# A change to a kernel

A Trainium2 kernel in Tile for eight cores. Each change is traced through the code before it is run; then its result is given, and at the end why.

## The inputs

From the reference program:

~~~python
kernel_name = 'mk_adaln_ffn_d2_seqx_r8_3965dc'
~~~

The reference program's inputs, by name, type and shape, before any split over the cores:

~~~text
x: bfloat16 [8, 128, 128]
cond_8: bfloat16 [8, 8]
L0_cond_W_base: bfloat16 [128, 128]
L0_cond_b_base: bfloat16 [128]
L0_cond_As: bfloat16 [8, 16, 128]
L0_cond_Bs: bfloat16 [8, 128, 16]
L0_ffn_router_w: bfloat16 [8, 128]
L0_ffn_w1: bfloat16 [8, 512, 128]
L0_ffn_b1: bfloat16 [8, 512]
L0_ffn_w2: bfloat16 [8, 128, 512]
L0_ffn_b2: bfloat16 [8, 128]
L1_cond_W_up: bfloat16 [8, 256, 128]
L1_cond_b_up: bfloat16 [8, 256]
L1_cond_W_gate: bfloat16 [8, 256, 128]
L1_cond_b_gate: bfloat16 [8, 256]
L1_cond_W_down: bfloat16 [8, 128, 256]
L1_cond_b_down: bfloat16 [8, 128]
L1_ffn_Wg: bfloat16 [128, 8]
L1_ffn_W1: bfloat16 [8, 128, 512]
L1_ffn_b1: bfloat16 [8, 512]
L1_ffn_W2: bfloat16 [8, 512, 128]
L1_ffn_b2: bfloat16 [8, 128]
~~~

## The kernel

This version passes the check below.

~~~python
import concourse.bass as bass
from concourse import mybir
from concourse.masks import make_identity
A = mybir.ActivationFunctionType
O = mybir.AluOpType
E = mybir.EngineType
BF = mybir.dt.bfloat16
F32 = mybir.dt.float32
ALL8 = ("core_a", "core_b", "hbm")
GROUPS = [list(range(8))]
def input_shard_spec():
    return {"x": (ALL8, None, None), "cond_8": (ALL8, None)}
def kernel(tc, ins, outs):
    nc = tc.nc
    out = outs[0]
    ins = {k: v[tuple(slice(None) for _ in v.shape)] for k, v in ins.items()}
    with tc.sbuf_pool(name="sb", bufs=1) as P, tc.psum_pool(name="ps", bufs=1) as Q:
        def sb(name, shape, dt=BF):
            return P.tile(shape, dt, name=name)
        def ps(name, shape, bank, dt=F32):
            return Q.tile(shape, dt, name=name, offset=2048 * bank)
        x_tc = sb("x_tc", [128, 128])
        wbase = sb("wbase", [128, 128])
        as_n = sb("as_n", [128, 128])
        bs_n = sb("bs_n", [128, 8, 16])
        w_er = sb("w_er", [128, 1])
        condr = sb("condr", [1, 8])
        padA = sb("padA", [128, 896])
        rw_n, b1r, b2r, bbase = padA[:, 0:128], padA[:, 128:640], padA[:, 640:768], padA[:, 768:896]
        padB = sb("padB", [128, 1280])
        B1r, B2r, bd_r = padB[:, 0:512], padB[:, 512:640], padB[:, 640:768]
        bu_r, bg_r = padB[:, 768:1024], padB[:, 1024:1280]
        w1n = [sb(f"w1n{e}", [128, 4, 128]) for e in range(8)]
        w2n = [sb(f"w2n{e}", [128, 512]) for e in range(8)]
        wu_n = sb("wu_n", [128, 2, 128])
        wg_n = sb("wg_n", [128, 2, 128])
        wd_n = sb("wd_n", [128, 256])
        wgs = sb("wgs", [128, 8])
        W1 = [sb(f"W1_{q}", [128, 2, 512]) for q in range(4)]
        W2 = [sb(f"W2_{q}", [128, 2, 4, 128]) for q in range(4)]
        idf = sb("idf", [128, 128], F32)
        idb = sb("idb", [128, 128])
        sel = sb("sel", [128, 8, 128])
        ones = sb("ones", [128, 128])
        LT = sb("LT", [128, 128])
        LA = sb("LA", [128, 8, 128])
        wdg = sb("wdg", [128, 2, 128], F32)
        wgd = sb("wgd", [128, 128])
        gbp = sb("gbp", [128, 128])
        warm = sb("warm", [128, 128])
        bsT = sb("bsT", [128, 128])
        weh = sb("weh", [128, 128])
        wel = sb("wel", [128, 128])
        xT = sb("xT", [128, 128])
        xch = sb("xch", [128, 128])
        xcl = sb("xcl", [128, 128])
        rwT = sb("rwT", [128, 8])
        b1c = sb("b1c", [128, 4, 8], F32)
        wT = [sb(f"wT{e}", [128, 8, 128]) for e in range(8)]
        acc = sb("acc", [128, 128], F32)
        g = sb("g", [128, 8], F32)
        gT = sb("gT", [128, 128])
        x1h = sb("x1h", [128, 128])
        x1l = sb("x1l", [128, 128])
        wuT = sb("wuT", [128, 6, 128])
        bdc = sb("bdc", [128, 1])
        hb = [sb(f"h{i}", [128, 4, 128]) for i in range(3)]
        cmax = sb("cmax", [1, 8], F32)
        cidx = sb("cidx", [1, 8], mybir.dt.uint32)
        lg = sb("lg", [128, 8], F32)
        m8 = sb("m8", [128, 8], F32)
        th = sb("th", [128, 8], F32)
        ee = sb("ee", [128, 8], F32)
        zz = sb("zz", [128, 4], F32)
        sil = sb("sil", [128, 2, 128], F32)
        hid = sb("hid", [128, 2, 128], F32)
        hidb = sb("hidb", [128, 2, 128])
        xc1 = sb("xc1", [128, 128])
        sc = sb("sc", [128, 8], F32)
        nsc = sb("nsc", [128, 8], F32)
        G = sb("G", [128, 8], F32)
        cnt = sb("cnt", [128, 8, 2], F32)
        cn2 = sb("cn2", [128, 8], F32)
        gm = sb("gm", [128, 8], F32)
        ob = sb("ob", [128, 128])
        every = sb("every", [128, 8, 128])
        jv = [sb(f"jv{i}", [128, 512]) for i in range(2)]
        ja = [sb(f"ja{i}", [128, 512]) for i in range(2)]
        dummy_bank = [None]
        def dummies(n, bank):
            if n:
                d = ps("dum", [128, 128], bank)
                for _ in range(n):
                    nc.tensor.matmul(d[:], lhsT=warm[:], rhs=warm[:], start=True, stop=True)
        with tc.manual_schedule():
            nc.vector.memset(warm[:], 0.0)
            nc.vector.memset(padA[:].bitcast(F32), 0.0)
            make_identity(nc, idf[:])
            nc.gpsimd.memset(padB[:].bitcast(F32), 0.0)
            nc.vector.memset(ones[:].bitcast(F32), 0.0)
            nc.vector.memset(ones[0:1], 1.0)
            nc.scalar.preload_act_table_set("silu_and_others")
            nc.sync.dma_start(out=x_tc[:], in_=ins["x"][0])
            nc.scalar.dma_start(out=bs_n[:], in_=ins["L0_cond_Bs"].rearrange("e o r -> o e r"))
            nc.sync.dma_start(out=wbase[:], in_=ins["L0_cond_W_base"])
            nc.scalar.dma_start(out=w_er[:], in_=ins["cond_8"][0].unsqueeze(1).to_broadcast([8, 16]))
            nc.sync.dma_start(out=as_n[:], in_=ins["L0_cond_As"].rearrange("e r c -> (e r) c"))
            nc.scalar.dma_start(out=condr[:], in_=ins["cond_8"])
            nc.gpsimd.dma_start(out=rw_n[0:8], in_=ins["L0_ffn_router_w"])
            nc.gpsimd.dma_start(out=b1r[0:8], in_=ins["L0_ffn_b1"])
            nc.gpsimd.dma_start(out=bbase[0:1], in_=ins["L0_cond_b_base"].unsqueeze(0))
            nc.gpsimd.dma_start(out=b2r[0:8], in_=ins["L0_ffn_b2"])
            for e in range(8):
                nc.sync.dma_start(out=w1n[e][:], in_=ins["L0_ffn_w1"][e].rearrange("(p j) c -> p j c", j=4))
                nc.sync.dma_start(out=w2n[e][:], in_=ins["L0_ffn_w2"][e])
            nc.vector.tensor_copy(idb[:], idf[:])
            nc.vector.max(cmax[:], condr[:])
            nc.vector.max_index(cidx[:], cmax[:], condr[:])
            ei = nc.sync.value_load(cidx[0:1, 0:1], min_val=0, max_val=7)
            nc.sync.dma_start(out=wu_n[:], in_=ins["L1_cond_W_up"][bass.ds(ei, 1)].rearrange("a (p j) d -> p (a j) d", j=2))
            nc.sync.dma_start(out=wg_n[:], in_=ins["L1_cond_W_gate"][bass.ds(ei, 1)].rearrange("a (p j) d -> p (a j) d", j=2))
            nc.sync.dma_start(out=wd_n[:], in_=ins["L1_cond_W_down"][bass.ds(ei, 1)].rearrange("a d h -> d (a h)"))
            nc.sync.dma_start(out=wgs[:], in_=ins["L1_ffn_Wg"])
            nc.sync.dma_start(out=bu_r[0:1], in_=ins["L1_cond_b_up"][bass.ds(ei, 1)])
            nc.sync.dma_start(out=bg_r[0:1], in_=ins["L1_cond_b_gate"][bass.ds(ei, 1)])
            nc.sync.dma_start(out=bd_r[0:1], in_=ins["L1_cond_b_down"][bass.ds(ei, 1)])
            nc.sync.dma_start(out=B1r[0:8], in_=ins["L1_ffn_b1"])
            nc.sync.dma_start(out=B2r[0:8], in_=ins["L1_ffn_b2"])
            for q in range(4):
                nc.sync.dma_start(out=W1[q][:], in_=ins["L1_ffn_W1"][2 * q:2 * q + 2].rearrange("e h f -> h e f"))
                nc.sync.dma_start(out=W2[q][:], in_=ins["L1_ffn_W2"][2 * q:2 * q + 2].rearrange("e (p j) h -> p e j h", j=4))
            nc.gpsimd.memset(gbp[:].bitcast(F32), 0.0)
            nc.gpsimd.memset(LT[:].bitcast(F32), 0.0)
            nc.gpsimd.memset(LA[64:128].bitcast(F32), 0.0)
            nc.gpsimd.memset(wdg[:], 0.0)
            nc.gpsimd.memset(wgd[:].bitcast(F32), 0.0)
            nc.gpsimd.memset(sel[:].bitcast(F32), 0.0)
            nc.gpsimd.tensor_copy(sel[0:8], idf[0:8, 0:8].unsqueeze(2).to_broadcast([8, 8, 128]))
            nc.gpsimd.tensor_copy(sel[32:40], idf[32:40, 32:40].unsqueeze(2).to_broadcast([8, 8, 128]))
            nc.gpsimd.tensor_copy(wgd[:, 0:8], wgs[:])
            nc.gpsimd.tensor_copy(wgd[:, 32:40], wgs[:])
            dummies(24, 5)
            pt = ps("pt", [128, 1024], 0, BF)
            nc.tensor.transpose(pt[:, 128:256], x_tc[:], idb[:])
            nc.tensor.transpose(pt[:, 0:128], bs_n[:].rearrange("o e r -> o (e r)"), idb[:])
            nc.vector.tensor_scalar(bsT[:], pt[:, 0:128], w_er[:, 0:1], 2.0, O.mult, O.mult)
            nc.vector.tensor_copy(xT[:], pt[:, 128:256])
            pw = ps("pw", [128, 128], 6)
            nc.tensor.matmul(pw[:], lhsT=wbase[:], rhs=idb[:], start=True, stop=False)
            dummies(2, 5)
            nc.tensor.matmul(pw[:], lhsT=as_n[:], rhs=bsT[:], start=False, stop=True)
            pr = ps("pr", [128, 40], 4, BF)
            nc.tensor.transpose(pr[:, 0:8], rw_n, idb[:, 0:8])
            for j in range(4):
                nc.tensor.transpose(pr[:, 8 + 8 * j:16 + 8 * j], b1r[:, j::4], idb[:, 0:8])
            nc.scalar.activation(weh[:], pw[:], A.Copy)
            nc.vector.tensor_tensor(wel[:], pw[:], weh[:], O.subtract)
            nc.vector.tensor_copy(rwT[:], pr[:, 0:8])
            nc.vector.tensor_copy(b1c[:], pr[:, 8:40].rearrange("p (j e) -> p j e", j=4))
            def transp(e):
                t = ps(f"t{e}", [128, 8, 128], e % 2, BF)
                for j in range(4):
                    nc.tensor.transpose(t[:, j], w1n[e][:, j], idb[:])
                for j in range(4):
                    nc.tensor.transpose(t[:, 4 + j], w2n[e][:, j::4], idb[:])
                nc.vector.tensor_copy(wT[e][:], t[:])
            def up(e):
                u = ps(f"u{e}", [128, 4, 128], 2 + e % 2)
                h = hb[e % 3]
                for j in range(4):
                    nc.tensor.matmul(u[:, j], lhsT=wT[e][:, j], rhs=xch[:], start=True, stop=True)
                for j in range(4):
                    if e == 7 and j % 2 == 1:
                        nc.vector.tensor_scalar(h[:, j], u[:, j], b1c[:, j, e:e + 1], 0.0, O.add, O.max)
                    else:
                        nc.scalar.activation(h[:, j], u[:, j], A.Relu, bias=b1c[:, j, e:e + 1])
            def down(e):
                y = ps(f"y{e}", [128, 128], 4 + e % 2)
                h = hb[e % 3]
                for j in range(4):
                    nc.tensor.matmul(y[:], lhsT=h[:, j], rhs=wT[e][:, 4 + j], start=(j == 0), stop=(j == 3))
                return y
            def comb(e, y):
                nc.vector.scalar_tensor_tensor(acc[:], y[:], g[:, e:e + 1], acc[:], O.mult, O.add)
            px = ps("px", [128, 128], 7)
            nc.tensor.matmul(px[:], lhsT=bbase, rhs=ones[:], start=True, stop=False)
            nc.tensor.matmul(px[:], lhsT=weh[:], rhs=xT[:], start=False, stop=False)
            nc.tensor.matmul(px[:], lhsT=wel[:], rhs=xT[:], start=False, stop=True)
            nc.scalar.activation(xch[:], px[:], A.Copy)
            nc.vector.tensor_tensor(xcl[:], px[:], xch[:], O.subtract)
            transp(0)
            pl = ps("pl", [128, 8], 6)
            nc.tensor.matmul(pl[:], lhsT=xch[:], rhs=rwT[:], start=True, stop=False)
            nc.tensor.matmul(pl[:], lhsT=xcl[:], rhs=rwT[:], start=False, stop=True)
            nc.vector.tensor_copy(lg[:], pl[:])
            nc.vector.max(m8[:], lg[:])
            nc.vector.tensor_scalar(ee[:], lg[:], m8[:, 0:1], None, O.subtract)
            nc.scalar.activation(th[:], ee[:], A.Tanh, scale=0.5)
            transp(1)
            up(0)
            nc.vector.tensor_scalar(ee[:], th[:], -1.0, 1.0, O.mult, O.add)
            nc.vector.reciprocal(ee[:], ee[:])
            nc.vector.scalar_tensor_tensor(ee[:], th[:], 1.0, ee[:], O.add, O.mult, accum_out=zz[:, 0:1])
            nc.vector.scalar_tensor_tensor(ee[:], lg[:], m8[:, 1:2], ee[:], O.is_ge, O.mult, accum_out=zz[:, 1:2])
            transp(2)
            nc.vector.scalar_tensor_tensor(zz[:, 2:3], zz[:, 0:1], 1e-9, zz[:, 1:2], O.mult, O.add)
            nc.vector.reciprocal(zz[:, 3:4], zz[:, 2:3])
            nc.vector.tensor_scalar(g[:], ee[:], zz[:, 3:4], None, O.mult)
            nc.vector.tensor_scalar(gbp[:, 0:8], ee[:], zz[:, 3:4], None, O.mult)
            up(1)
            ys = {0: down(0)}
            transp(3)
            pg = ps("pg", [128, 128], 6, BF)
            nc.tensor.transpose(pg[:], gbp[:], idb[:])
            nc.vector.tensor_copy(gT[:], pg[:])
            pa = ps("pa", [128, 128], 7)
            nc.tensor.matmul(pa[:], lhsT=idb[:], rhs=x_tc[:], start=True, stop=False)
            up(2)
            nc.tensor.matmul(pa[:], lhsT=gT[:], rhs=b2r, start=False, stop=True)
            nc.vector.tensor_copy(acc[:], pa[:])
            for e in range(1, 8):
                if e + 3 < 8:
                    transp(e + 3)
                comb(e - 1, ys[e - 1])
                if e == 5:
                    t = ps("tc1", [128, 6, 128], 0, BF)
                    for j in range(2):
                        nc.tensor.transpose(t[:, j], wu_n[:, j], idb[:])
                        nc.tensor.transpose(t[:, 2 + j], wg_n[:, j], idb[:])
                        nc.tensor.transpose(t[:, 4 + j], wd_n[:, j::2], idb[:])
                    nc.vector.tensor_copy(wuT[:], t[:])
                    pd = ps("pd", [128, 3, 8], 6)
                    for j in range(2):
                        nc.tensor.matmul(pd[:, j], lhsT=wd_n[:, j::2], rhs=wgs[:], start=True, stop=True)
                    nc.tensor.matmul(pd[:, 2, 0:1], lhsT=bd_r, rhs=ones[:, 0:1], start=True, stop=True)
                    nc.vector.tensor_copy(wdg[:, :, 0:8], pd[:, 0:2])
                    nc.vector.tensor_copy(wdg[:, :, 32:40], pd[:, 0:2])
                    nc.vector.tensor_copy(bdc[:], pd[:, 2, 0:1])
                if e + 2 < 8:
                    up(e + 2)
                ys[e] = down(e)
            pu = ps("pu", [128, 2, 512], 0)
            pgt = ps("pgt", [128, 2, 512], 2)
            for j in range(2):
                nc.tensor.matmul(pu[:, j, 0:128], lhsT=bu_r[:, j::2], rhs=ones[:], start=True, stop=False)
                nc.tensor.matmul(pgt[:, j, 0:128], lhsT=bg_r[:, j::2], rhs=ones[:], start=True, stop=False)
            comb(7, ys[7])
            px1 = ps("px1", [128, 128], 6)
            dummies(4, 7)
            nc.tensor.transpose(px1[:], acc[:], idf[:])
            nc.scalar.activation(x1h[:], px1[:], A.Copy)
            nc.vector.tensor_tensor(x1l[:], px1[:], x1h[:], O.subtract)
            dummies(5, 7)
            for src, last in ((x1h, False), (x1l, True)):
                for j in range(2):
                    nc.tensor.matmul(pu[:, j, 0:128], lhsT=wuT[:, j], rhs=src[:], start=False, stop=last)
                for j in range(2):
                    nc.tensor.matmul(pgt[:, j, 0:128], lhsT=wuT[:, 2 + j], rhs=src[:], start=False, stop=last)
            nc.scalar.activation(sil[:], pu[:, :, 0:128], A.Silu)
            nc.scalar.preload_act_table_set("gelu_and_others")
            nc.vector.tensor_tensor(hid[:], sil[:], pgt[:, :, 0:128], O.mult)
            nc.vector.tensor_copy(hidb[:], hid[:])
            pS = ps("pS", [128, 128], 4)
            nc.tensor.matmul(pS[:], lhsT=wgd[:], rhs=bdc[:, 0:1].to_broadcast([128, 128]), start=True, stop=False)
            pc = ps("pc", [128, 128], 5)
            nc.tensor.matmul(pc[:], lhsT=bd_r, rhs=ones[:], start=True, stop=False)
            dummies(9, 7)
            for j in range(2):
                nc.tensor.matmul(pS[:], lhsT=wdg[:, j], rhs=hid[:, j], start=False, stop=(j == 1))
            for j in range(2):
                nc.tensor.matmul(pc[:], lhsT=wuT[:, 4 + j], rhs=hidb[:, j], start=False, stop=(j == 1))
            nc.vector.tensor_copy(LT[0:40], pS[0:40])
            nc.vector.tensor_tensor(LT[32:40], pS[32:40], LT[32:40], O.subtract)
            with tc.collective(replica_groups=GROUPS, shared_outs=[LA[0:64]], sems=1) as cc:
                (recv,) = cc.sems
                cc.remote_dma_broadcast_einops(LA[0:64], LT[0:64], remote_sem=recv, repeat="R p f -> S p R f")
                cc.wait_inc(recv, 16, acquire=[LA[0:64]])
            nc.scalar.activation(xc1[:], pc[:], A.Copy)
            po = ps("po", [128, 8], 7)
            dummies(4, 6)
            nc.tensor.matmul(po[:], lhsT=LT[:], rhs=sel[:, :, 0], start=True, stop=True)
            nc.vector.tensor_copy(sc[:], po[:])
            nc.vector.tensor_scalar(nsc[:], po[:], -1.0, None, O.mult)
            nc.scalar.activation(G[:], sc[:], A.Tanh, scale=0.5)
            nc.vector.tensor_scalar(G[:], G[:], 0.5, 0.5, O.mult, O.add)
            yb = [ps(f"yb{i}", [128, 4, 128], 6 + i) for i in range(2)]
            def up1(e):
                u = ps(f"v{e}", [128, 4, 128], 4 + e % 2)
                w = W1[e // 2][:, e % 2]
                for j in range(4):
                    nc.tensor.matmul(u[:, j], lhsT=B1r[:, j::4], rhs=sel[:, e], start=True, stop=False)
                    nc.tensor.matmul(u[:, j], lhsT=w[:, j::4], rhs=xc1[:], start=False, stop=True)
                nc.scalar.activation(hb[e % 3][:], u[:], A.Gelu)
            def down1(e):
                y = yb[e // 4][:, e % 4]
                w = W2[e // 2][:, e % 2]
                nc.tensor.matmul(y, lhsT=sel[:, e], rhs=B2r, start=True, stop=False)
                for j in range(4):
                    nc.tensor.matmul(y, lhsT=hb[e % 3][:, j], rhs=w[:, j], start=False, stop=(j == 3))
            def fill(e, k):
                bank = (0 if e % 2 == 0 else 2) + k
                r = ps(f"r{e}_{k}", [128, 512], bank)
                nc.tensor.matmul(r[:], lhsT=sel[:, e], rhs=LA[:, 4 * k:4 * k + 4].rearrange("p r t -> p (r t)"), start=True, stop=True)
                if e % 2 == 0:
                    nc.vector.tensor_scalar(jv[k][:], r[:], sc[:, e:e + 1], 0.0, O.is_gt, O.add, accum_out=cnt[:, e, k:k + 1])
                else:
                    nc.scalar.activation(ja[k][:], r[:], A.Sign, bias=nsc[:, e:e + 1], accum_out=cnt[:, e, k:k + 1])
            def mask(e):
                thr = 255.5 if e % 2 == 0 else -512.0
                nc.vector.tensor_tensor(cn2[:, e:e + 1], cnt[:, e, 0:1], cnt[:, e, 1:2], O.add)
                nc.vector.scalar_tensor_tensor(gm[:, e:e + 1], cn2[:, e:e + 1], thr, G[:, e:e + 1], O.is_lt, O.mult)
            def comb1(e, last=False):
                nc.vector.scalar_tensor_tensor((ob if last else acc)[:], yb[e // 4][:, e % 4], gm[:, e:e + 1], acc[:], O.mult, O.add)
            up1(0)
            for e in range(1, 5):
                up1(e)
                down1(e - 1)
            fill(0, 0)
            fill(0, 1)
            up1(5)
            down1(4)
            fill(2, 0)
            fill(1, 0)
            fill(2, 1)
            fill(1, 1)
            up1(6)
            down1(5)
            mask(0)
            comb1(0)
            fill(4, 0)
            fill(3, 0)
            fill(4, 1)
            fill(3, 1)
            mask(2)
            comb1(2)
            up1(7)
            down1(6)
            mask(1)
            comb1(1)
            down1(7)
            fill(6, 0)
            fill(5, 0)
            fill(6, 1)
            fill(5, 1)
            mask(4)
            comb1(4)
            mask(3)
            comb1(3)
            fill(7, 0)
            fill(7, 1)
            mask(6)
            comb1(6)
            mask(5)
            comb1(5)
            mask(7)
            comb1(7, last=True)
            with tc.collective(replica_groups=GROUPS, shared_outs=[every[:]], sems=1) as cc:
                (recv,) = cc.sems
                cc.remote_dma_broadcast_einops(every[:], ob[:], remote_sem=recv, repeat="R p f -> S p R f")
                cc.wait_inc(recv, 16, acquire=[every[:]])
            nc.sync.dma_start(out=out.rearrange("r p f -> p r f"), in_=every[:])
~~~

## The check

Each version is built for the chip and then run in the instruction-level simulator with its race detector on. The run must end, and the outputs must be finite and agree with the reference within bounds. A version can fail by a data race, a semaphore race, a deadlock, NaN or inf, wrong values, a read of memory that it has not written, or a refusal by the build. The simulator fills memory that was never written with NaN and refuses most reads of bytes that still belong to an earlier tile. Tile gives a tile its slot at its first write; tiles of one tag take their slots in the order in which the code first writes them, while other ready work may be reordered; a deadlock over slots is found when the kernel is built.

## Change 1, to the kernel above

~~~diff
--- before.py
+++ after.py
@@ -27,9 +27,9 @@
         condr = sb("condr", [1, 8])
         padA = sb("padA", [128, 896])
         rw_n, b1r, b2r, bbase = padA[:, 0:128], padA[:, 128:640], padA[:, 640:768], padA[:, 768:896]
-        padB = sb("padB", [128, 1280])
-        B1r, B2r, bd_r = padB[:, 0:512], padB[:, 512:640], padB[:, 640:768]
-        bu_r, bg_r = padB[:, 768:1024], padB[:, 1024:1280]
+        padB = sb("padB", [128, 2176])
+        B1r, B2r, bd_r = padB[:, 0:512], padB[:, 1152:2176], padB[:, 512:640]
+        bu_r, bg_r = padB[:, 640:896], padB[:, 896:1152]
         w1n = [sb(f"w1n{e}", [128, 4, 128]) for e in range(8)]
         w2n = [sb(f"w2n{e}", [128, 512]) for e in range(8)]
         wu_n = sb("wu_n", [128, 2, 128])
@@ -57,7 +57,10 @@
         rwT = sb("rwT", [128, 8])
         b1c = sb("b1c", [128, 4, 8], F32)
         wT = [sb(f"wT{e}", [128, 8, 128]) for e in range(8)]
-        acc = sb("acc", [128, 128], F32)
+        yv = [sb(f"yv{i}", [128, 128]) for i in range(2)]
+        dg = sb("dg", [128, 8, 128])
+        ye = sb("ye", [128, 8, 128])
+        dm = [sb(f"dm{i}", [128, 128]) for i in range(8)]
         g = sb("g", [128, 8], F32)
         gT = sb("gT", [128, 128])
         x1h = sb("x1h", [128, 128])
@@ -84,9 +87,8 @@
         gm = sb("gm", [128, 8], F32)
         ob = sb("ob", [128, 128])
         every = sb("every", [128, 8, 128])
-        jv = [sb(f"jv{i}", [128, 512]) for i in range(2)]
+        jv = [sb(f"jv{i}", [128, 1024]) for i in range(2)]
         ja = [sb(f"ja{i}", [128, 512]) for i in range(2)]
-        dummy_bank = [None]
         def dummies(n, bank):
             if n:
                 d = ps("dum", [128, 128], bank)
@@ -99,176 +101,198 @@
             nc.gpsimd.memset(padB[:].bitcast(F32), 0.0)
             nc.vector.memset(ones[:].bitcast(F32), 0.0)
             nc.vector.memset(ones[0:1], 1.0)
+            nc.vector.tensor_copy(idb[:], idf[:])
+            nc.sync.dma_start(out=bs_n[:], in_=ins["L0_cond_Bs"].rearrange("e o r -> o e r"))
+            nc.scalar.dma_start(out=w_er[:], in_=ins["cond_8"][0].unsqueeze(1).to_broadcast([8, 16]))
+            nc.sync.dma_start(out=x_tc[:], in_=ins["x"][0])
+            nc.scalar.dma_start(out=as_n[:], in_=ins["L0_cond_As"].rearrange("e r c -> (e r) c"))
+            nc.scalar.dma_start(out=wbase[:], in_=ins["L0_cond_W_base"])
             nc.scalar.preload_act_table_set("silu_and_others")
-            nc.sync.dma_start(out=x_tc[:], in_=ins["x"][0])
-            nc.scalar.dma_start(out=bs_n[:], in_=ins["L0_cond_Bs"].rearrange("e o r -> o e r"))
-            nc.sync.dma_start(out=wbase[:], in_=ins["L0_cond_W_base"])
-            nc.scalar.dma_start(out=w_er[:], in_=ins["cond_8"][0].unsqueeze(1).to_broadcast([8, 16]))
-            nc.sync.dma_start(out=as_n[:], in_=ins["L0_cond_As"].rearrange("e r c -> (e r) c"))
-            nc.scalar.dma_start(out=condr[:], in_=ins["cond_8"])
+            nc.gpsimd.dma_start(out=bbase[0:1], in_=ins["L0_cond_b_base"].unsqueeze(0))
             nc.gpsimd.dma_start(out=rw_n[0:8], in_=ins["L0_ffn_router_w"])
             nc.gpsimd.dma_start(out=b1r[0:8], in_=ins["L0_ffn_b1"])
-            nc.gpsimd.dma_start(out=bbase[0:1], in_=ins["L0_cond_b_base"].unsqueeze(0))
+            nc.gpsimd.dma_start(out=condr[:], in_=ins["cond_8"])
             nc.gpsimd.dma_start(out=b2r[0:8], in_=ins["L0_ffn_b2"])
             for e in range(8):
                 nc.sync.dma_start(out=w1n[e][:], in_=ins["L0_ffn_w1"][e].rearrange("(p j) c -> p j c", j=4))
                 nc.sync.dma_start(out=w2n[e][:], in_=ins["L0_ffn_w2"][e])
-            nc.vector.tensor_copy(idb[:], idf[:])
-            nc.vector.max(cmax[:], condr[:])
-            nc.vector.max_index(cidx[:], cmax[:], condr[:])
-            ei = nc.sync.value_load(cidx[0:1, 0:1], min_val=0, max_val=7)
-            nc.sync.dma_start(out=wu_n[:], in_=ins["L1_cond_W_up"][bass.ds(ei, 1)].rearrange("a (p j) d -> p (a j) d", j=2))
-            nc.sync.dma_start(out=wg_n[:], in_=ins["L1_cond_W_gate"][bass.ds(ei, 1)].rearrange("a (p j) d -> p (a j) d", j=2))
-            nc.sync.dma_start(out=wd_n[:], in_=ins["L1_cond_W_down"][bass.ds(ei, 1)].rearrange("a d h -> d (a h)"))
-            nc.sync.dma_start(out=wgs[:], in_=ins["L1_ffn_Wg"])
-            nc.sync.dma_start(out=bu_r[0:1], in_=ins["L1_cond_b_up"][bass.ds(ei, 1)])
-            nc.sync.dma_start(out=bg_r[0:1], in_=ins["L1_cond_b_gate"][bass.ds(ei, 1)])
-            nc.sync.dma_start(out=bd_r[0:1], in_=ins["L1_cond_b_down"][bass.ds(ei, 1)])
-            nc.sync.dma_start(out=B1r[0:8], in_=ins["L1_ffn_b1"])
-            nc.sync.dma_start(out=B2r[0:8], in_=ins["L1_ffn_b2"])
-            for q in range(4):
-                nc.sync.dma_start(out=W1[q][:], in_=ins["L1_ffn_W1"][2 * q:2 * q + 2].rearrange("e h f -> h e f"))
-                nc.sync.dma_start(out=W2[q][:], in_=ins["L1_ffn_W2"][2 * q:2 * q + 2].rearrange("e (p j) h -> p e j h", j=4))
             nc.gpsimd.memset(gbp[:].bitcast(F32), 0.0)
             nc.gpsimd.memset(LT[:].bitcast(F32), 0.0)
             nc.gpsimd.memset(LA[64:128].bitcast(F32), 0.0)
             nc.gpsimd.memset(wdg[:], 0.0)
             nc.gpsimd.memset(wgd[:].bitcast(F32), 0.0)
             nc.gpsimd.memset(sel[:].bitcast(F32), 0.0)
+            nc.gpsimd.dma_start(out=wgs[:], in_=ins["L1_ffn_Wg"])
+            nc.gpsimd.dma_start(out=B1r[0:8], in_=ins["L1_ffn_b1"])
+            nc.gpsimd.dma_start(out=B2r[0:1], in_=ins["L1_ffn_b2"].rearrange("e h -> (e h)").unsqueeze(0))
             nc.gpsimd.tensor_copy(sel[0:8], idf[0:8, 0:8].unsqueeze(2).to_broadcast([8, 8, 128]))
             nc.gpsimd.tensor_copy(sel[32:40], idf[32:40, 32:40].unsqueeze(2).to_broadcast([8, 8, 128]))
             nc.gpsimd.tensor_copy(wgd[:, 0:8], wgs[:])
             nc.gpsimd.tensor_copy(wgd[:, 32:40], wgs[:])
-            dummies(24, 5)
+            dummies(34, 6)
             pt = ps("pt", [128, 1024], 0, BF)
-            nc.tensor.transpose(pt[:, 128:256], x_tc[:], idb[:])
             nc.tensor.transpose(pt[:, 0:128], bs_n[:].rearrange("o e r -> o (e r)"), idb[:])
             nc.vector.tensor_scalar(bsT[:], pt[:, 0:128], w_er[:, 0:1], 2.0, O.mult, O.mult)
+            nc.tensor.transpose(pt[:, 128:256], x_tc[:], idb[:])
             nc.vector.tensor_copy(xT[:], pt[:, 128:256])
             pw = ps("pw", [128, 128], 6)
             nc.tensor.matmul(pw[:], lhsT=wbase[:], rhs=idb[:], start=True, stop=False)
-            dummies(2, 5)
             nc.tensor.matmul(pw[:], lhsT=as_n[:], rhs=bsT[:], start=False, stop=True)
+            nc.scalar.activation(weh[:], pw[:], A.Copy)
             pr = ps("pr", [128, 40], 4, BF)
             nc.tensor.transpose(pr[:, 0:8], rw_n, idb[:, 0:8])
             for j in range(4):
                 nc.tensor.transpose(pr[:, 8 + 8 * j:16 + 8 * j], b1r[:, j::4], idb[:, 0:8])
-            nc.scalar.activation(weh[:], pw[:], A.Copy)
+            px = ps("px", [128, 128], 7)
+            nc.tensor.matmul(px[:], lhsT=bbase, rhs=ones[:], start=True, stop=False)
+            nc.tensor.matmul(px[:], lhsT=weh[:], rhs=xT[:], start=False, stop=False)
             nc.vector.tensor_tensor(wel[:], pw[:], weh[:], O.subtract)
+            nc.scalar.activation(xch[:], px[:], A.Copy)
+            nc.vector.tensor_copy(b1c[:], pr[:, 8:40].rearrange("p (j e) -> p j e", j=4))
             nc.vector.tensor_copy(rwT[:], pr[:, 0:8])
-            nc.vector.tensor_copy(b1c[:], pr[:, 8:40].rearrange("p (j e) -> p j e", j=4))
-            def transp(e):
+            def transp(e, split=False):
                 t = ps(f"t{e}", [128, 8, 128], e % 2, BF)
                 for j in range(4):
                     nc.tensor.transpose(t[:, j], w1n[e][:, j], idb[:])
+                if split:
+                    nc.vector.tensor_copy(wT[e][:, 0:4], t[:, 0:4])
                 for j in range(4):
                     nc.tensor.transpose(t[:, 4 + j], w2n[e][:, j::4], idb[:])
-                nc.vector.tensor_copy(wT[e][:], t[:])
-            def up(e):
+                if split:
+                    nc.vector.tensor_copy(wT[e][:, 4:8], t[:, 4:8])
+                else:
+                    nc.vector.tensor_copy(wT[e][:], t[:])
+            def up(e, dve=()):
                 u = ps(f"u{e}", [128, 4, 128], 2 + e % 2)
                 h = hb[e % 3]
                 for j in range(4):
                     nc.tensor.matmul(u[:, j], lhsT=wT[e][:, j], rhs=xch[:], start=True, stop=True)
                 for j in range(4):
-                    if e == 7 and j % 2 == 1:
+                    if j in dve:
                         nc.vector.tensor_scalar(h[:, j], u[:, j], b1c[:, j, e:e + 1], 0.0, O.add, O.max)
                     else:
                         nc.scalar.activation(h[:, j], u[:, j], A.Relu, bias=b1c[:, j, e:e + 1])
+            y4 = [ps(f"y{i}", [128, 128], 4) if i == 0 else Q.tile([128, 128], F32, name=f"y{i}", offset=2048 * 4 + 512 * i) for i in range(4)]
             def down(e):
-                y = ps(f"y{e}", [128, 128], 4 + e % 2)
+                y = y4[e % 4]
                 h = hb[e % 3]
                 for j in range(4):
                     nc.tensor.matmul(y[:], lhsT=h[:, j], rhs=wT[e][:, 4 + j], start=(j == 0), stop=(j == 3))
-                return y
-            def comb(e, y):
-                nc.vector.scalar_tensor_tensor(acc[:], y[:], g[:, e:e + 1], acc[:], O.mult, O.add)
-            px = ps("px", [128, 128], 7)
-            nc.tensor.matmul(px[:], lhsT=bbase, rhs=ones[:], start=True, stop=False)
-            nc.tensor.matmul(px[:], lhsT=weh[:], rhs=xT[:], start=False, stop=False)
+                nc.vector.tensor_copy(yv[e % 2][:], y[:])
+            pa = ps("pa", [128, 128], 5)
+            def comb(e):
+                nc.tensor.matmul(pa[:], lhsT=yv[e % 2][:], rhs=dg[:, e], start=False, stop=(e == 7))
+            transp(0, split=True)
             nc.tensor.matmul(px[:], lhsT=wel[:], rhs=xT[:], start=False, stop=True)
-            nc.scalar.activation(xch[:], px[:], A.Copy)
             nc.vector.tensor_tensor(xcl[:], px[:], xch[:], O.subtract)
-            transp(0)
+            up(0)
+            transp(1)
             pl = ps("pl", [128, 8], 6)
             nc.tensor.matmul(pl[:], lhsT=xch[:], rhs=rwT[:], start=True, stop=False)
             nc.tensor.matmul(pl[:], lhsT=xcl[:], rhs=rwT[:], start=False, stop=True)
             nc.vector.tensor_copy(lg[:], pl[:])
             nc.vector.max(m8[:], lg[:])
+            nc.vector.max(cmax[:], condr[:])
             nc.vector.tensor_scalar(ee[:], lg[:], m8[:, 0:1], None, O.subtract)
+            nc.vector.max_index(cidx[:], cmax[:], condr[:])
             nc.scalar.activation(th[:], ee[:], A.Tanh, scale=0.5)
-            transp(1)
-            up(0)
+            nc.tensor.matmul(pa[:], lhsT=x_tc[:], rhs=idb[:], start=True, stop=False)
+            transp(2)
+            up(1)
             nc.vector.tensor_scalar(ee[:], th[:], -1.0, 1.0, O.mult, O.add)
             nc.vector.reciprocal(ee[:], ee[:])
             nc.vector.scalar_tensor_tensor(ee[:], th[:], 1.0, ee[:], O.add, O.mult, accum_out=zz[:, 0:1])
             nc.vector.scalar_tensor_tensor(ee[:], lg[:], m8[:, 1:2], ee[:], O.is_ge, O.mult, accum_out=zz[:, 1:2])
-            transp(2)
             nc.vector.scalar_tensor_tensor(zz[:, 2:3], zz[:, 0:1], 1e-9, zz[:, 1:2], O.mult, O.add)
             nc.vector.reciprocal(zz[:, 3:4], zz[:, 2:3])
             nc.vector.tensor_scalar(g[:], ee[:], zz[:, 3:4], None, O.mult)
-            nc.vector.tensor_scalar(gbp[:, 0:8], ee[:], zz[:, 3:4], None, O.mult)
-            up(1)
-            ys = {0: down(0)}
+            nc.gpsimd.tensor_copy(gbp[:, 0:8], g[:])
+            for e in range(8):
+                nc.gpsimd.tensor_scalar(dg[:, e], idb[:], g[:, e:e + 1], 1.0, O.mult, O.mult)
+            ei = nc.sync.value_load(cidx[0:1, 0:1], min_val=0, max_val=7)
+            nc.sync.dma_start(out=wu_n[:], in_=ins["L1_cond_W_up"][bass.ds(ei, 1)].rearrange("a (p j) d -> p (a j) d", j=2))
+            nc.sync.dma_start(out=wg_n[:], in_=ins["L1_cond_W_gate"][bass.ds(ei, 1)].rearrange("a (p j) d -> p (a j) d", j=2))
+            nc.sync.dma_start(out=wd_n[:], in_=ins["L1_cond_W_down"][bass.ds(ei, 1)].rearrange("a d h -> d (a h)"))
+            ep = nc.gpsimd.value_load(cidx[0:1, 0:1], min_val=0, max_val=7)
+            nc.gpsimd.dma_start(out=bu_r[0:1], in_=ins["L1_cond_b_up"][bass.ds(ep, 1)])
+            nc.gpsimd.dma_start(out=bg_r[0:1], in_=ins["L1_cond_b_gate"][bass.ds(ep, 1)])
+            nc.gpsimd.dma_start(out=bd_r[0:1], in_=ins["L1_cond_b_down"][bass.ds(ep, 1)])
+            for q in range(4):
+                nc.sync.dma_start(out=W1[q][:], in_=ins["L1_ffn_W1"][2 * q:2 * q + 2].rearrange("e h f -> h e f"))
+                nc.sync.dma_start(out=W2[q][:], in_=ins["L1_ffn_W2"][2 * q:2 * q + 2].rearrange("e (p j) h -> p e j h", j=4))
             transp(3)
+            down(0)
+            up(2)
             pg = ps("pg", [128, 128], 6, BF)
             nc.tensor.transpose(pg[:], gbp[:], idb[:])
             nc.vector.tensor_copy(gT[:], pg[:])
-            pa = ps("pa", [128, 128], 7)
-            nc.tensor.matmul(pa[:], lhsT=idb[:], rhs=x_tc[:], start=True, stop=False)
-            up(2)
-            nc.tensor.matmul(pa[:], lhsT=gT[:], rhs=b2r, start=False, stop=True)
-            nc.vector.tensor_copy(acc[:], pa[:])
-            for e in range(1, 8):
-                if e + 3 < 8:
-                    transp(e + 3)
-                comb(e - 1, ys[e - 1])
-                if e == 5:
+            transp(4)
+            down(1)
+            comb(0)
+            for e in range(3, 8):
+                up(e, dve={3: (), 4: (3,), 5: (3,), 6: (3,), 7: (2, 3)}[e])
+                if e == 3:
+                    nc.tensor.matmul(pa[:], lhsT=b2r, rhs=gT[:], start=False, stop=False)
+                if e + 2 < 8:
+                    transp(e + 2)
+                if e == 6:
                     t = ps("tc1", [128, 6, 128], 0, BF)
                     for j in range(2):
                         nc.tensor.transpose(t[:, j], wu_n[:, j], idb[:])
                         nc.tensor.transpose(t[:, 2 + j], wg_n[:, j], idb[:])
                         nc.tensor.transpose(t[:, 4 + j], wd_n[:, j::2], idb[:])
                     nc.vector.tensor_copy(wuT[:], t[:])
+                if e == 7:
                     pd = ps("pd", [128, 3, 8], 6)
                     for j in range(2):
                         nc.tensor.matmul(pd[:, j], lhsT=wd_n[:, j::2], rhs=wgs[:], start=True, stop=True)
                     nc.tensor.matmul(pd[:, 2, 0:1], lhsT=bd_r, rhs=ones[:, 0:1], start=True, stop=True)
-                    nc.vector.tensor_copy(wdg[:, :, 0:8], pd[:, 0:2])
-                    nc.vector.tensor_copy(wdg[:, :, 32:40], pd[:, 0:2])
-                    nc.vector.tensor_copy(bdc[:], pd[:, 2, 0:1])
-                if e + 2 < 8:
-                    up(e + 2)
-                ys[e] = down(e)
-            pu = ps("pu", [128, 2, 512], 0)
-            pgt = ps("pgt", [128, 2, 512], 2)
+                down(e - 1)
+                comb(e - 2)
+            pug = ps("pug", [128, 4, 128], 7)
             for j in range(2):
-                nc.tensor.matmul(pu[:, j, 0:128], lhsT=bu_r[:, j::2], rhs=ones[:], start=True, stop=False)
-                nc.tensor.matmul(pgt[:, j, 0:128], lhsT=bg_r[:, j::2], rhs=ones[:], start=True, stop=False)
-            comb(7, ys[7])
-            px1 = ps("px1", [128, 128], 6)
-            dummies(4, 7)
-            nc.tensor.transpose(px1[:], acc[:], idf[:])
-            nc.scalar.activation(x1h[:], px1[:], A.Copy)
-            nc.vector.tensor_tensor(x1l[:], px1[:], x1h[:], O.subtract)
-            dummies(5, 7)
+                nc.tensor.matmul(pug[:, j], lhsT=bu_r[:, j::2], rhs=ones[:], start=(j == 0), stop=False, skip_group_check=True)
+                nc.tensor.matmul(pug[:, 2 + j], lhsT=bg_r[:, j::2], rhs=ones[:], start=False, stop=False, skip_group_check=True)
+            comb(6)
+            down(7)
+            nc.vector.tensor_copy(wdg[:, :, 0:8], pd[:, 0:2])
+            nc.vector.tensor_copy(wdg[:, :, 32:40], pd[:, 0:2])
+            nc.vector.tensor_copy(bdc[:], pd[:, 2, 0:1])
+            us = {}
+            def bias1(e):
+                u = us[e] = ps(f"v{e}", [128, 4, 128], (0, 1, 2, 3, 6, 7, 6, 7)[e])
+                for j in range(4):
+                    nc.tensor.matmul(u[:, j], lhsT=B1r[:, j::4], rhs=sel[:, e], start=(j == 0), stop=False, skip_group_check=True)
+            def up1(e):
+                u = us[e]
+                w = W1[e // 2][:, e % 2]
+                for j in range(4):
+                    nc.tensor.matmul(u[:, j], lhsT=w[:, j::4], rhs=xc1[:], start=False, stop=(j == 3), skip_group_check=True)
+                nc.scalar.activation(hb[e % 3][:], u[:], A.Gelu)
+            bias1(0)
+            bias1(1)
+            comb(7)
+            nc.scalar.activation(x1h[:], pa[:], A.Copy)
+            nc.vector.tensor_tensor(x1l[:], pa[:], x1h[:], O.subtract)
+            bias1(2)
+            dummies(2, 6)
             for src, last in ((x1h, False), (x1l, True)):
-                for j in range(2):
-                    nc.tensor.matmul(pu[:, j, 0:128], lhsT=wuT[:, j], rhs=src[:], start=False, stop=last)
-                for j in range(2):
-                    nc.tensor.matmul(pgt[:, j, 0:128], lhsT=wuT[:, 2 + j], rhs=src[:], start=False, stop=last)
-            nc.scalar.activation(sil[:], pu[:, :, 0:128], A.Silu)
+                for j in range(4):
+                    nc.tensor.matmul(pug[:, j], lhsT=wuT[:, j], rhs=src[:], start=False, stop=(last and j == 3), skip_group_check=True)
+            for j in range(2):
+                nc.scalar.activation(sil[:, j], pug[:, j], A.Silu)
+                nc.vector.tensor_tensor(hid[:, j], sil[:, j], pug[:, 2 + j], O.mult)
+            nc.vector.tensor_copy(hidb[:], hid[:])
             nc.scalar.preload_act_table_set("gelu_and_others")
-            nc.vector.tensor_tensor(hid[:], sil[:], pgt[:, :, 0:128], O.mult)
-            nc.vector.tensor_copy(hidb[:], hid[:])
-            pS = ps("pS", [128, 128], 4)
-            nc.tensor.matmul(pS[:], lhsT=wgd[:], rhs=bdc[:, 0:1].to_broadcast([128, 128]), start=True, stop=False)
-            pc = ps("pc", [128, 128], 5)
-            nc.tensor.matmul(pc[:], lhsT=bd_r, rhs=ones[:], start=True, stop=False)
-            dummies(9, 7)
+            pS = ps("pS", [128, 128], 6)
+            nc.tensor.matmul(pS[:], lhsT=wgd[:], rhs=bdc[:, 0:1].to_broadcast([128, 128]), start=True, stop=False, skip_group_check=True)
+            pc = Q.tile([128, 128], F32, name="pc", offset=2048 * 6 + 512)
+            nc.tensor.matmul(pc[:], lhsT=bd_r, rhs=ones[:], start=False, stop=False, skip_group_check=True)
+            bias1(3)
             for j in range(2):
-                nc.tensor.matmul(pS[:], lhsT=wdg[:, j], rhs=hid[:, j], start=False, stop=(j == 1))
+                nc.tensor.matmul(pS[:], lhsT=wdg[:, j], rhs=hid[:, j], start=False, stop=(j == 1), skip_group_check=True)
             for j in range(2):
-                nc.tensor.matmul(pc[:], lhsT=wuT[:, 4 + j], rhs=hidb[:, j], start=False, stop=(j == 1))
+                nc.tensor.matmul(pc[:], lhsT=wuT[:, 4 + j], rhs=hidb[:, j], start=False, stop=(j == 1), skip_group_check=True)
             nc.vector.tensor_copy(LT[0:40], pS[0:40])
             nc.vector.tensor_tensor(LT[32:40], pS[32:40], LT[32:40], O.subtract)
             with tc.collective(replica_groups=GROUPS, shared_outs=[LA[0:64]], sems=1) as cc:
@@ -276,86 +300,99 @@
                 cc.remote_dma_broadcast_einops(LA[0:64], LT[0:64], remote_sem=recv, repeat="R p f -> S p R f")
                 cc.wait_inc(recv, 16, acquire=[LA[0:64]])
             nc.scalar.activation(xc1[:], pc[:], A.Copy)
+            yb = [ps(f"yb{i}", [128, 4, 128], 4 + i) for i in range(2)]
+            for i in range(2):
+                nc.tensor.matmul(yb[i][:], lhsT=ones[:], rhs=B2r[:, 512 * i:512 * i + 512], start=True, stop=False, skip_group_check=True)
+            for e in range(4):
+                up1(e)
             po = ps("po", [128, 8], 7)
-            dummies(4, 6)
             nc.tensor.matmul(po[:], lhsT=LT[:], rhs=sel[:, :, 0], start=True, stop=True)
             nc.vector.tensor_copy(sc[:], po[:])
             nc.vector.tensor_scalar(nsc[:], po[:], -1.0, None, O.mult)
             nc.scalar.activation(G[:], sc[:], A.Tanh, scale=0.5)
             nc.vector.tensor_scalar(G[:], G[:], 0.5, 0.5, O.mult, O.add)
-            yb = [ps(f"yb{i}", [128, 4, 128], 6 + i) for i in range(2)]
-            def up1(e):
-                u = ps(f"v{e}", [128, 4, 128], 4 + e % 2)
-                w = W1[e // 2][:, e % 2]
-                for j in range(4):
-                    nc.tensor.matmul(u[:, j], lhsT=B1r[:, j::4], rhs=sel[:, e], start=True, stop=False)
-                    nc.tensor.matmul(u[:, j], lhsT=w[:, j::4], rhs=xc1[:], start=False, stop=True)
-                nc.scalar.activation(hb[e % 3][:], u[:], A.Gelu)
             def down1(e):
                 y = yb[e // 4][:, e % 4]
                 w = W2[e // 2][:, e % 2]
-                nc.tensor.matmul(y, lhsT=sel[:, e], rhs=B2r, start=True, stop=False)
-                for j in range(4):
-                    nc.tensor.matmul(y, lhsT=hb[e % 3][:, j], rhs=w[:, j], start=False, stop=(j == 3))
-            def fill(e, k):
-                bank = (0 if e % 2 == 0 else 2) + k
-                r = ps(f"r{e}_{k}", [128, 512], bank)
+                for j in range(4):
+                    nc.tensor.matmul(y, lhsT=hb[e % 3][:, j], rhs=w[:, j], start=False, stop=(j == 3), skip_group_check=True)
+            def yevac(i):
+                nc.vector.tensor_copy(ye[:, 4 * i:4 * i + 4], yb[i][:])
+            def fill(e, bank, k):
+                r = ps(f"r{e}_{k}", [128, 512], bank + k)
                 nc.tensor.matmul(r[:], lhsT=sel[:, e], rhs=LA[:, 4 * k:4 * k + 4].rearrange("p r t -> p (r t)"), start=True, stop=True)
-                if e % 2 == 0:
-                    nc.vector.tensor_scalar(jv[k][:], r[:], sc[:, e:e + 1], 0.0, O.is_gt, O.add, accum_out=cnt[:, e, k:k + 1])
-                else:
+                return r
+            def rank_v(e, bank):
+                r = ps(f"r{e}", [128, 1024], bank)
+                for k in range(2):
+                    nc.tensor.matmul(r[:, 512 * k:512 * k + 512], lhsT=sel[:, e], rhs=LA[:, 4 * k:4 * k + 4].rearrange("p r t -> p (r t)"), start=True, stop=True)
+                nc.vector.tensor_scalar(jv[e % 2][:], r[:], sc[:, e:e + 1], 0.0, O.is_gt, O.add, accum_out=cnt[:, e, 0:1])
+                nc.vector.scalar_tensor_tensor(gm[:, e:e + 1], cnt[:, e, 0:1], 255.5, G[:, e:e + 1], O.is_lt, O.mult)
+            def rank_a(e, bank):
+                for k in range(2):
+                    r = ps(f"r{e}_{k}", [128, 512], bank + k)
+                    nc.tensor.matmul(r[:], lhsT=sel[:, e], rhs=LA[:, 4 * k:4 * k + 4].rearrange("p r t -> p (r t)"), start=True, stop=True)
                     nc.scalar.activation(ja[k][:], r[:], A.Sign, bias=nsc[:, e:e + 1], accum_out=cnt[:, e, k:k + 1])
-            def mask(e):
-                thr = 255.5 if e % 2 == 0 else -512.0
+            def mask_a(e):
                 nc.vector.tensor_tensor(cn2[:, e:e + 1], cnt[:, e, 0:1], cnt[:, e, 1:2], O.add)
-                nc.vector.scalar_tensor_tensor(gm[:, e:e + 1], cn2[:, e:e + 1], thr, G[:, e:e + 1], O.is_lt, O.mult)
-            def comb1(e, last=False):
-                nc.vector.scalar_tensor_tensor((ob if last else acc)[:], yb[e // 4][:, e % 4], gm[:, e:e + 1], acc[:], O.mult, O.add)
-            up1(0)
-            for e in range(1, 5):
-                up1(e)
-                down1(e - 1)
-            fill(0, 0)
-            fill(0, 1)
+                nc.vector.scalar_tensor_tensor(gm[:, e:e + 1], cn2[:, e:e + 1], -512.0, G[:, e:e + 1], O.is_lt, O.mult)
+            def diag(e, eng):
+                eng.tensor_scalar(dm[e][:], idb[:], gm[:, e:e + 1], 1.0, O.mult, O.mult)
+            pf = [None]
+            def comb1(e, first=False, last=False):
+                if first:
+                    pf[0] = ps("pf", [128, 128], 4)
+                    nc.tensor.matmul(pf[0][:], lhsT=x1h[:], rhs=idb[:], start=True, stop=False)
+                    nc.tensor.matmul(pf[0][:], lhsT=x1l[:], rhs=idb[:], start=False, stop=False)
+                nc.tensor.matmul(pf[0][:], lhsT=dm[e][:], rhs=ye[:, e], start=False, stop=last)
+            down1(0)
+            down1(1)
+            bias1(4)
+            up1(4)
+            rank_v(0, 0)
+            down1(2)
+            bias1(5)
             up1(5)
+            down1(3)
+            rank_v(1, 2)
+            yevac(0)
+            diag(0, nc.gpsimd)
+            bias1(6)
+            up1(6)
             down1(4)
-            fill(2, 0)
-            fill(1, 0)
-            fill(2, 1)
-            fill(1, 1)
-            up1(6)
+            rank_v(2, 0)
+            diag(1, nc.gpsimd)
+            bias1(7)
+            up1(7)
             down1(5)
-            mask(0)
-            comb1(0)
-            fill(4, 0)
-            fill(3, 0)
-            fill(4, 1)
-            fill(3, 1)
-            mask(2)
+            down1(6)
+            rank_a(5, 6)
+            down1(7)
+            rank_v(3, 2)
+            yevac(1)
+            diag(2, nc.gpsimd)
+            rank_a(6, 6)
+            rank_v(4, 0)
+            diag(3, nc.gpsimd)
+            comb1(0, first=True)
+            comb1(1)
             comb1(2)
-            up1(7)
-            down1(6)
-            mask(1)
-            comb1(1)
-            down1(7)
-            fill(6, 0)
-            fill(5, 0)
-            fill(6, 1)
-            fill(5, 1)
-            mask(4)
+            rank_a(7, 6)
+            mask_a(5)
+            mask_a(6)
+            diag(5, nc.gpsimd)
+            diag(6, nc.gpsimd)
+            diag(4, nc.vector)
+            comb1(3)
+            comb1(5)
+            comb1(6)
             comb1(4)
-            mask(3)
-            comb1(3)
-            fill(7, 0)
-            fill(7, 1)
-            mask(6)
-            comb1(6)
-            mask(5)
-            comb1(5)
-            mask(7)
+            mask_a(7)
+            diag(7, nc.vector)
             comb1(7, last=True)
+            nc.vector.tensor_copy(ob[:], pf[0][:])
             with tc.collective(replica_groups=GROUPS, shared_outs=[every[:]], sems=1) as cc:
                 (recv,) = cc.sems
-                cc.remote_dma_broadcast_einops(every[:], ob[:], remote_sem=recv, repeat="R p f -> S p R f")
+                cc.remote_dma_broadcast_einops(every[:].rearrange("p r f -> p (r f)"), ob[:], remote_sem=recv, repeat="R (a b) f -> S (R a) (b f)", sizes=dict(a=16, b=8))
                 cc.wait_inc(recv, 16, acquire=[every[:]])
-            nc.sync.dma_start(out=out.rearrange("r p f -> p r f"), in_=every[:])
+            nc.sync.dma_start(out=out.rearrange("r (a b) f -> (r a) (b f)", b=8), in_=every[:].rearrange("p r f -> p (r f)"))
~~~

### Trace

1. The diff, hunk by hunk.
- `padB` grows from 1280 to 2176 columns. `B2r` becomes columns 1152:2176, and `bd_r`, `bu_r`, `bg_r` move.
- `acc` goes. `yv` (2), `dg`, `ye` and `dm` (8) come. `jv` widens to 1024.
- The prologue loads are reordered; several move to the gpsimd queue, and `value_load` now also runs on gpsimd.
- Layer 0: four `y4` tiles share bank 4. `pa` in bank 5 becomes an open accumulation, fed by `comb` through `dg`.
- `pug` sits in bank 7; `pS` and `pc` share bank 6. `bias1` and `up1` use banks (0,1,2,3,6,7,6,7).
- Layer 1: `for e in range(4): up1(e)` precedes all `down1`. `yb` is in banks 4 and 5. Ranks use `rank_v`/`rank_a`, and `comb1` accumulates in `pf`.
- The last collective and the store use a new layout.
- `hb` lies between two hunks and is in neither: it keeps `range(3)`.

2. `padB` slices: 0:512, 512:640, 640:896, 896:1152, 1152:2176 tile the 2176 columns without overlap. The memset covers all of it as 1088 fp32 words before the row DMAs. `B2r[0:1]` receives 8·128 = 1024 values, which matches. `ones` is 1 only on row 0, so `lhsT=ones[:]` with `rhs=B2r[:, 512 * i:512 * i + 512]` adds expert biases from row 0. Correct.

3. Orientation in layer 0. `lhsT=x_tc, rhs=idb` gives x transposed, [c, t]. `y` is [t, c], so `lhsT=yv, rhs=dg[:, e]` gives y[t,c]·g[t] at [c, t]. `lhsT=b2r, rhs=gT` is also [c, t]. `x1h` read from `pa` is therefore already transposed, as `pug` needs. `pf` begins with `lhsT=x1h, rhs=idb`, back to [t, c], and `dm` times `ye` is [t, c]. These agree.

4. Does an open group in `pa` lose its has_written bits? The Trainium skill's PSUM page says a first matmul clears the bits of the whole bank in the quadrants it writes. Bank 5 sees no other start until `yb1`, which comes after `x1h` and `x1l` read `pa`. `pug` starts only at j=0 and its other three regions find clear bits. `pc` starts False after `pS` cleared bank 6, so it overwrites and then adds. No flag is lost.

5. Layer 0 ring slots. `yv`: `down(2)` writes slot 0 after `comb(0)`; in the loop at e=3, `down(2)`, `comb(1)`; at e=7, `down(6)`, `comb(5)`; then `comb(6)`, `down(7)`, `comb(7)`. Each slot is read before reuse. `hb` in layer 0: `up(2)` takes slot 2, `up(3)` takes slot 0 after `down(0)`, `up(4)` slot 1 after `down(1)`, and `up(7)` slot 1 after `down(4)`. Sound.

6. Shared banks. `y0` to `y3` lie in one bank at 512-byte offsets, and the vector copy of `y0` can meet `down(1)` writing `y1`. Likewise `LT` reads `pS` while PE writes `pc`. The PSUM page makes two engines in one bank and quadrant a collision even at disjoint columns. Whether the builder orders these across separate tiles at explicit offsets, pads them or refuses them is not in the printed lines. This stays possible, not certain.

7. Layer 1 PSUM slots. v0 to v3 take banks 0 to 3 after `tc1`, `t7`, `u6`, `u7` are read. v4 takes bank 6 after `pS` and `pc`; v5 takes bank 7 after `po`, which follows `pug`. v6 and v7 follow v4 and v5. `rank_v(0, 0)` takes banks 0 and 1 after the Gelus of v0 and v1, and `rank_a(5, 6)` takes 6 and 7 after v6 and v7. `pf` takes bank 4 after `yevac(0)`. All in order.

8. Layer 1 `hb` slots. The writer is `nc.scalar.activation(hb[e % 3][:], u[:], A.Gelu)`, the reader `lhsT=hb[e % 3][:, j]`. By hand, from `for e in range(4): up1(e)`:
- up1(0) writes slot 0, up1(1) slot 1, up1(2) slot 2, up1(3) slot 0.
- Only then does `down1(0)` come, and it reads slot 0.

Is there any `down1` between? The definition of `down1` itself stands after the loop, so none can run earlier. In the passing version the loop ran `up1(e)` then `down1(e - 1)`, so slot 0 was read before up1(3).

9. Following it on. `down1(0)` multiplies expert 3's Gelu output by `W2[0][:, 0]`, expert 0's weights, into `yb[0][:, 0]`. The tile tracker sees a plain later read after the latest write, so it orders `down1(0)` behind up1(3); there is no race and nothing to refuse. The rest is right: down1(1) reads slot 1 before up1(4); down1(2) reads slot 2 before up1(5); down1(3) reads slot 0, holding expert 3; up1(6) follows; down1(4) precedes up1(7); down1(5), (6), (7) read 2, 0, 1.

10. Does the wrong column reach the output? `yevac(0)` copies it to `ye[:, 0]`, and `comb1(0)` weights it by `gm` of expert 0. That mask keeps scores with fewer than 256 above, about a quarter of the 1024 tokens, with a sigmoid weight. Those tokens get an unrelated finite vector for expert 0. The tolerance is not printed, but this is a whole expert's contribution, far from rounding.

11. Ranks. `rank_v` counts over 1024 columns against 255.5; for Sign sums, 2g − 1023 < −512 is the same cut. The r tile of 4 KiB is read by one vector instruction across two banks, which the advanced page allows, while each matmul stays in one bank. `gm` is written before `diag` reads it.

12. The final collective. Partition 16R + p//8, free (p%8)·128 + f, against `r (a b) f -> (r a) (b f)` with b=8: the same map, and it covers all of `every`. Closed.

13. Weighing. The slot overwrite of step 8 is certain on every schedule and gives finite wrong numbers. The bank sharing of step 6 could stop the build or raise a conflict first, but depends on unprinted builder behaviour. The forecast is wrong values: three `hb` buffers are asked to hold four live experts, so expert 0's down projection should use expert 3's hidden state.

Verdict before the run: it gives wrong values (chance of passing: 5 in 100).

### Result

The version was refused by the build.

~~~text
AssertionError: offset=8704 for "y1" in pool "ps" must be at least 0 and a multiple of 2048, the PSUM bank size
~~~

## Trying a fix

The build refuses "y1" in pool "ps": 2048 * 4 + 512 = 8704 is no multiple of 2048. The change's `y4` list sets it off. `y2` (9216), `y3` (9728) and `pc` (2048 * 6 + 512 = 12800) have the same slip; step 6 left a refusal open. The repair needs one bank-aligned tile per shared bank, sliced by column: this keeps the sharing and puts both engines' accesses under one tensor's tracking. Moving `y1` to `y3` to banks of their own would cost banks that are in use. A second fault, found by step 8, lies behind it: `up1(3)` overwrites `hb` slot 0 before `down1(0)` reads it. Four live experts need a fourth buffer and `e % 4` in layer 1, which keeps the four early `up1` calls.

~~~diff
--- before.py
+++ after.py
@@ -68,5 +68,5 @@
         wuT = sb("wuT", [128, 6, 128])
         bdc = sb("bdc", [128, 1])
-        hb = [sb(f"h{i}", [128, 4, 128]) for i in range(3)]
+        hb = [sb(f"h{i}", [128, 4, 128]) for i in range(4)]
         cmax = sb("cmax", [1, 8], F32)
         cidx = sb("cidx", [1, 8], mybir.dt.uint32)
@@ -173,7 +173,7 @@
                     else:
                         nc.scalar.activation(h[:, j], u[:, j], A.Relu, bias=b1c[:, j, e:e + 1])
-            y4 = [ps(f"y{i}", [128, 128], 4) if i == 0 else Q.tile([128, 128], F32, name=f"y{i}", offset=2048 * 4 + 512 * i) for i in range(4)]
+            y4 = ps("y4", [128, 4, 128], 4)
             def down(e):
-                y = y4[e % 4]
+                y = y4[:, e % 4]
                 h = hb[e % 3]
                 for j in range(4):
@@ -269,5 +269,5 @@
                 for j in range(4):
                     nc.tensor.matmul(u[:, j], lhsT=w[:, j::4], rhs=xc1[:], start=False, stop=(j == 3), skip_group_check=True)
-                nc.scalar.activation(hb[e % 3][:], u[:], A.Gelu)
+                nc.scalar.activation(hb[e % 4][:], u[:], A.Gelu)
             bias1(0)
             bias1(1)
@@ -285,7 +285,7 @@
             nc.vector.tensor_copy(hidb[:], hid[:])
             nc.scalar.preload_act_table_set("gelu_and_others")
-            pS = ps("pS", [128, 128], 6)
+            pSc = ps("pSc", [128, 2, 128], 6)
+            pS, pc = pSc[:, 0], pSc[:, 1]
             nc.tensor.matmul(pS[:], lhsT=wgd[:], rhs=bdc[:, 0:1].to_broadcast([128, 128]), start=True, stop=False, skip_group_check=True)
-            pc = Q.tile([128, 128], F32, name="pc", offset=2048 * 6 + 512)
             nc.tensor.matmul(pc[:], lhsT=bd_r, rhs=ones[:], start=False, stop=False, skip_group_check=True)
             bias1(3)
@@ -316,5 +316,5 @@
                 w = W2[e // 2][:, e % 2]
                 for j in range(4):
-                    nc.tensor.matmul(y, lhsT=hb[e % 3][:, j], rhs=w[:, j], start=False, stop=(j == 3), skip_group_check=True)
+                    nc.tensor.matmul(y, lhsT=hb[e % 4][:, j], rhs=w[:, j], start=False, stop=(j == 3), skip_group_check=True)
             def yevac(i):
                 nc.vector.tensor_copy(ye[:, 4 * i:4 * i + 4], yb[i][:])
~~~

Every PSUM tile now starts on a bank: `y4` fills 2048 bytes, `pSc` 1024. The fourth `hb` tile adds 1 KiB per partition, and `down1(0)` to `down1(3)` precede `up1(4)` to `up1(7)` on their slots. The refusal may have hidden others: `yb[i][:]` is three-dimensional against a flat `rhs`, `px` is read inside an open group, and bfloat16 `yv` and `dg` may move routing ranks. The known faults are closed, so passing is somewhat likelier than not. Chance of passing: 60 in 100.

The patched version stopped with an error in the simulator.

~~~text
concourse.bass_interp.WorkerFailure: Worker process crashed during simulation: 1 (exit code 1), 2 (exit code 1), 3 (exit code 1), 4 (exit code 1), 5 (exit code 1), 6 (exit code 1), 7 (exit code 1), 8 (exit code 1)
Worker 1 raised RuntimeError: Attempt to read from psum tensor px_309 but that data is in the middle of an accumulation group.
(The other workers' errors are in this exception's `raised`, and on stderr.)
~~~

### A second try, on top of the first

The first fault is gone: the build accepts the bank-aligned tiles, and another fault that the refusal hid now shows. Worker 1 names `px_309`, the tile `px`. Its group opens with `bbase`, adds `weh` with `stop=False`, and is then read by `nc.scalar.activation(xch[:], px[:], A.Copy)`. Only after `transp(0, split=True)` does the `wel` matmul bring `stop=True`. The change moved the copy ahead of that matmul. The repair must close the group before the read, so the `wel` matmul goes before the copy; skipping the check would hide the open sum. `pug` and the `v` tiles give `stop` only to column block 3, although blocks 0 to 2 are read too. If groups are followed per block, these likely stay open, so each block gets its own closing flag.

~~~diff
--- before.py
+++ after.py
@@ -148,4 +148,5 @@
             nc.tensor.matmul(px[:], lhsT=weh[:], rhs=xT[:], start=False, stop=False)
             nc.vector.tensor_tensor(wel[:], pw[:], weh[:], O.subtract)
+            nc.tensor.matmul(px[:], lhsT=wel[:], rhs=xT[:], start=False, stop=True)
             nc.scalar.activation(xch[:], px[:], A.Copy)
             nc.vector.tensor_copy(b1c[:], pr[:, 8:40].rearrange("p (j e) -> p j e", j=4))
@@ -184,5 +185,4 @@
                 nc.tensor.matmul(pa[:], lhsT=yv[e % 2][:], rhs=dg[:, e], start=False, stop=(e == 7))
             transp(0, split=True)
-            nc.tensor.matmul(px[:], lhsT=wel[:], rhs=xT[:], start=False, stop=True)
             nc.vector.tensor_tensor(xcl[:], px[:], xch[:], O.subtract)
             up(0)
@@ -268,5 +268,5 @@
                 w = W1[e // 2][:, e % 2]
                 for j in range(4):
-                    nc.tensor.matmul(u[:, j], lhsT=w[:, j::4], rhs=xc1[:], start=False, stop=(j == 3), skip_group_check=True)
+                    nc.tensor.matmul(u[:, j], lhsT=w[:, j::4], rhs=xc1[:], start=False, stop=True, skip_group_check=True)
                 nc.scalar.activation(hb[e % 4][:], u[:], A.Gelu)
             bias1(0)
@@ -279,5 +279,5 @@
             for src, last in ((x1h, False), (x1l, True)):
                 for j in range(4):
-                    nc.tensor.matmul(pug[:, j], lhsT=wuT[:, j], rhs=src[:], start=False, stop=(last and j == 3), skip_group_check=True)
+                    nc.tensor.matmul(pug[:, j], lhsT=wuT[:, j], rhs=src[:], start=False, stop=last, skip_group_check=True)
             for j in range(2):
                 nc.scalar.activation(sil[:, j], pug[:, j], A.Silu)
~~~

`px` is complete before `xch` and `xcl` read it, in the kernel's earlier order, and every block of `pug` and `v0` to `v7` ends with a stop. The new stops clear no written-bits, so no sum changes. Blocks that begin with `start=False` could still trip the simulator's group tracking, and the bfloat16 rounding of `yv` and `dg` could move ranks past the bounds. These weigh less than the closed fault. Chance of passing: 68 in 100.

The patched version passed the check.

The run confirms the aligned tiles and the closed `px` group together; the patched version was not run on a chip. It cures the refusal, and keeps the shared banks and the four early `up1` calls. It gives up the early `xch` copy, which now waits for the `wel` matmul. The fourth `hb` buffer and the extra stops were tested by no run alone, and the stops rest on a guess about how groups are followed.

## Why change 1 failed

The build's rule decides the case: an explicit PSUM offset in a pool starts a bank. Before the change every PSUM tile went through `ps`, whose `offset=2048 * bank` can give nothing else. With one tile per bank, the sub-bank addresses become slices, and Tile orders the two engines inside it.

The second rule is the simulator's: it refuses a read of PSUM data whose accumulation group is still open. Before the change the `wel` matmul closed `px` before both of its readers. The Trainium skill's PSUM page says that hardware allows a synchronised read of a partial sum in mid-group, so this rule is the check's. The early copy also meant that `xch` rounded a sum without `wel`.

On a chip. The build refuses this version, so no program exists and nothing reaches a chip.

The trace in hindsight. Step 6 reached the place and stopped short. It left open whether the builder "orders these", "pads them or refuses them", and step 13 ranked this below the wrong values. The code offered a sign: `ps` can express only `2048 * bank`, and the list writes `if i == 0 else Q.tile(...)` to go around it. Tile also pads a PSUM tile to whole banks and does not let two live tiles share a bank. A build refusal comes before any value exists.

Step 8's finding is a sound reading, but no run shows it alone: the build stopped first, and the first try already gave `hb` a fourth buffer.

Step 4 covered only has_written bits. It did not look at the read of `px` into `xch` before any `stop=True`, which the first try's run then stopped at. Nor did it look at `pug` and the `u` of `up1`, where only column block 3 gets a stop before the reads. The patched version gives every block a stop, so no run shows whether those reads would have been refused.

To carry over. When a change places a PSUM tile with an explicit offset instead of the kernel's bank helper, check that the offset is a multiple of 2048; several results live in one bank at the same time have to be slices of one tile. When it moves a read of PSUM earlier, check that the group's `stop=True` matmul still comes before it.
